# A change to a kernel

A Trainium2 kernel in raw Bass. Each change is traced through the code before it is run; then its result is given, and at the end why.

## The inputs

The reference program's inputs, by name, type and shape:

~~~text
L0_attn_x: float32 [8, 256, 128]
L0_attn_in_w: float32 [256, 128]
L0_attn_in_b: float32 [256]
L0_attn_conv_w: float32 [256, 1, 4]
L0_attn_conv_b: float32 [256]
L0_attn_xp_w: float32 [32, 256]
L0_attn_xp_b: float32 [32]
L0_attn_out_w: float32 [128, 16]
L0_attn_out_b: float32 [128]
L0_ffn_w1_w: float32 [512, 128]
L0_ffn_w1_s: float32 [512]
L0_ffn_w2_w: float32 [512, 128]
L0_ffn_w2_s: float32 [512]
L0_ffn_h1_w: float32 [512, 512]
L0_ffn_h1_s: float32 [512]
L0_ffn_h2_w: float32 [512, 512]
L0_ffn_h2_s: float32 [512]
L0_ffn_w3_w: float32 [128, 512]
L0_ffn_w3_s: float32 [128]
L1_attn_wq: float32 [128, 1024]
L1_attn_wk: float32 [128, 1024]
L1_attn_wv: float32 [128, 1024]
L1_attn_wo: float32 [1024, 128]
L1_attn_W1: float32 [16, 64, 64]
L1_attn_b1: float32 [16, 1, 64]
L1_attn_theta: float32 [16, 64, 1]
L1_attn_theta_bias: float32 [16, 1, 1]
L1_attn_alpha: float32 [64]
L1_attn_gamma: float32 [16, 1, 64]
L1_attn_beta: float32 [16, 1, 64]
L1_ffn_gate_w: float32 [8, 128]
L1_ffn_gate_b: float32 [8]
L1_ffn_w1: float32 [8, 128, 512]
L1_ffn_b1: float32 [8, 512]
L1_ffn_w2: float32 [8, 512, 128]
L1_ffn_b2: float32 [8, 128]
L1_ffn_sw1: float32 [128, 512]
L1_ffn_sb1: float32 [512]
L1_ffn_sw2: float32 [512, 128]
L1_ffn_sb2: float32 [128]
~~~

## The kernel

This version passes the check below. Parts that the changes do not touch are left out, as marked.

~~~python
import itertools
from contextlib import ExitStack
import concourse.bass as bass
from concourse import mybir
F32 = mybir.dt.float32
F32R = mybir.dt.float32r
U32 = mybir.dt.uint32
ALU = mybir.AluOpType
ACT = mybir.ActivationFunctionType
AX_X = mybir.AxisListType.X
P = 128
BATCH, SEQ, D = 8, 256, 128
TOK = BATCH * SEQ
NB = 512
NBLK = TOK // NB
# ... lines 16 to 21 left out
NH, HD, CH = 16, 64, 64
NCH = SEQ // CH
NQ = NH // 2
QD = NQ * HD
EXP = 8
NE = EXP + 1
NT = TOK // P
# ... lines 29 to 34 left out
for _name, _n in (("in_b", DC), ("conv_w", DC * TAPS), ("conv_b", DC), ("w1_s", KC), ("w2_s", KC),
                  ("h1_s", KC), ("h2_s", KC), ("w3_s", 1), ("out_b", 1), ("gamma", NQ), ("beta", NQ),
                  ("b1", NE * KC), ("sb2", 1), ("theta", 2 * NQ), ("alpha", 1), ("inv_index", 1),
# ... lines 38 to 49 left out
def build(nc, a, out):
    with ExitStack() as ctx:
# ... lines 52 to 56 left out
        def signal(name, per):
            s = Signal(sem(name), per)
            credited.append(s)
# ... lines 60 to 78 left out
        wo = sb("wo", [P, NQ, D])
# ... lines 80 to 85 left out
        acc = sb("acc", [P, TOK])
        b1t = sb("b1t", [P, QUADS * 4 * KC])
        pos = sb("pos", [P, 2 * NT], U32)
# ... lines 89 to 92 left out
        row_no = sb("row_no", [P, NT])
# ... lines 94 to 120 left out
        xkT = cut(NQ * NB).rearrange("p (q n) -> p q n", q=NQ)
        xqT = cut(NQ * NB).rearrange("p (q n) -> p q n", q=NQ)
        hid = cut(KC * NB).rearrange("p (f n) -> p f n", f=KC)
        hidt = cut(2 * KC * P).rearrange("p (b f t) -> p b f t", b=2, f=KC)
        eta_all = cut(NT * NH)
# ... lines 126 to 131 left out
        def squares(p, n=HD):
            return sq[:, p * NQ * WIDE:(p + 1) * NQ * WIDE].rearrange("p (q d) -> p q d", d=WIDE)[:, :, 0:n]
# ... lines 134 to 146 left out
        xtok = wtile[:, :].rearrange("p w a n -> p (w a n)")[:, 0:NT * ROW].rearrange("p (j d) -> p j d", d=ROW)
        wk_f, wq_f, wv_f = sq2[:, :], sq[:, 0:NH * HD], wst[:, :, :].rearrange("p b n -> p (b n)")
        route = scratch[:, 0:NT * (NH + EXP)].rearrange("p (j w) -> p j w", j=NT)
# ... lines 150 to 158 left out
        rows, steps, ends, tiles, bases = (acc[:, 1536 + n:1536 + n + w] for n, w in (
            (0, 4 * QUADS), (64, NT), (80, EXP), (88, EXP), (96, EXP)))
        expert_of, posf = acc[:, 1664:1664 + 4 * QUADS], sq2[:, 768:768 + 2 * NT]
        matched = acc[:, 1728:1728 + 4 * QUADS * EXP]
        share = small[:, 256:256 + 2 * NT]
# ... lines 164 to 174 left out
        comb_dram = nc.dram_tensor("comb_dram", (NT * EXP, P), F32, kind="Internal").ap()
# ... lines 176 to 219 left out
        r_pe, r_act, r_dve = sem("r_pe"), sem("r_act"), sem("r_dve")
# ... lines 221 to 234 left out
        t_dma = sem("t_dma")
# ... lines 236 to 247 left out
        def take_slot(key, s, v):
            slots.append((key, s, v))
# ... lines 250 to 268 left out
            take_slot(("w3", i, 0), a_res.sem, a_res.at(i, 1))
            take_slot(("out", i, 0), a_res.sem, a_res.at(i, 2))
            if i == 0:
                take_slot(("prep", 0, 0), p_dve, 3)
            if i == 2:
                for p in range(2):
                    take_slot(("wt", 0, p), w_t, p + 1)
        slot_no = {k: n for n, (k, _, _) in enumerate(slots)}
        last_slot = {n % 7: (s, v) for n, (_, s, v) in enumerate(slots)}
        def slot_bank(*key):
            return bank(2) if key == ("norm", 1, NBLK - 1) else bank(slot_no[key] % 7)
        RING0 = 4
        ring = []
        def ring_pair(kind, i, c, who):
            ring.extend(((kind, i, (c, p)), who) for p in range(2))
        def ring_each(kind, i, who):
            ring.extend(((kind, i, q), who) for q in range(NQ))
# ... lines 286 to 293 stand in the diff
        def section_after(step):
# ... lines 295 to 303 stand in the diff
            return range(at + min(a, n), at + min(z, n))
        def ring_tiles(steps):
            for k in steps:
                if k == 0:
                    ring.append((("qt", 0, 0), r_act))
                if k >= 2:
                    ring.append((("y", k - 2, 0), r_act))
                if (k + 1) % 4 == 0 and k + 1 < TILES:
                    ring.append((("qt", (k + 1) // 4, 0), r_act))
# ... lines 313 to 321 stand in the diff
                ring_pair("v", i - 1, 2, r_act)
            ring_tiles(steps_of(i, 0, 0, 3))
            ring_pair("t", i, 1, r_act)
            if i == 0:
                ring_shared(0)
                ring_shared(1)
            ring_tiles(steps_of(i, 0, 3, 9))
            ring_pair("w", i, 0, r_dve)
            ring_pair("kt", i, 1, r_act)
            if i:
# ... lines 332 to 357 stand in the diff
                ring_pair("t", i + 1, 0, r_act)
            ring_tiles(steps_of(i, 3, 4, 9))
            ring_pair("w", i, 3, r_dve)
        ring_pair("v", NBLK - 1, 2, r_act)
        ring_pair("v", NBLK - 1, 3, r_act)
        ring_no = {k: n for n, (k, _) in enumerate(ring)}
        taken_no = {}
        for s in (r_act, r_dve):
            taken_no.update({k: n + 1 for n, k in enumerate(k for k, who in ring if who is s)})
        def ring_bank(key):
            return RING0 + ring_no[key] % 3
        def by_parity(t, p):
            return t[:, :].rearrange("p (q h d) -> p h q d", h=2, d=HD)[:, p]
        def heads_of(t):
            return t.rearrange("p (h q d) -> p h q d", h=2, d=HD)
        def half_of(t, b):
            return t[64 * b:64 * b + 64, QD:2 * QD]
# ... lines 375 to 378 left out
        def over_d(t):
            return t.unsqueeze(2).to_broadcast([P, NQ, HD])
        def qd(t):
            return t.rearrange("p (q d) -> p q d", q=NQ)
# ... lines 383 to 386 left out
        def _(sp):
# ... lines 388 to 428 left out
            def comb_of(i):
                if i:
                    sp.wait_ge(t_out.sem, t_out.at(i - 1, 1))
                sp.dma_start(combT[:, :].rearrange("e (j t) -> e j t", t=P),
                             comb_by_e[:, i * NCH:(i + 1) * NCH, :]).then_inc(b_cld.sem, 16)
# ... lines 434 to 439 left out
            def weights_in(k):
                if k >= WBUF:
                    sp.wait_ge(r_pe, ring_no["y", k - WBUF, 0] + 1)
                e = sp.value_load(tile_e[0:1, k:k + 1], min_val=0, max_val=EXP - 1)
                sp.dma_start(wbuf(k)[:, 0], a["mw1"][:, bass.ds(e, 1), :]).then_inc(w_ld[k % WBUF], 16)
                sp.dma_start(wbuf(k)[:, 1].rearrange("p (k d) -> p k d", d=D),
                             a["mw2"].rearrange("p (e k) d -> p e k d", k=KC)[:, bass.ds(e, 1)])\
                    .then_inc(w_ld[k % WBUF], 16)
            comb_of(0)
            sp.wait_ge(b_bias, 1)
            for i in range(NBLK):
                sp.wait_ge(x_st[i], 16)
            sp.dma_start(acc[:, :], x_dram).then_inc(x_ld, 16)
            sp.wait_ge(b_tile, 1)
            sp.wait_ge(x_sc, 2 * NT * 16)
            slots_in(0)
            for k in range(WBUF):
                weights_in(k)
            slots_in(1)
            for k in range(TILES):
                n = k // 4
                if k + WBUF < TILES:
# ... lines 462 to 469 stand in the diff
                sp.wait_ge(y_sc[m], 16 * len(range(m, TILES, 8)))
            for b in range(NBLK):
                sp.dma_start(got[:, b].rearrange("p (j s) d -> p j s d", s=2),
                             ys_dram[SLOTS + 2 * NB * b:SLOTS + 2 * NB * (b + 1)].rearrange("(j p s) d -> p j s d", p=P, s=2))\
                    .then_inc(g_ld[b], 16)
            for i in range(NBLK):
                if i == 0:
                    sp.wait_ge(r_dve, taken_no["fin", i, 0])
                elif i + 1 < NBLK:
                    sp.wait_ge(f_add, i)
                else:
                    sp.wait_ge(t_res.sem, t_res.at(i, 1))
                sp.dma_start(out[:, i * NB:(i + 1) * NB], acc[:, i * NB:(i + 1) * NB]).then_inc(t_dma, 16)
            sp.wait_ge(t_dma, NBLK * 16)
        @block.gpsimd
        def _(pool):
            pool.memset(eps_ln[:, 0:1], LN_EPS).then_inc(eps_set, 1)
# ... lines 487 to 519 left out
            def split_tokens(i):
                pool.tensor_copy(xb_s[:, 0], xn[:, i * NB:(i + 1) * NB]).then_inc(b_xs.sem, 1)
                pool.wait_ge(b_xs.sem, b_xs.at(i, 1))
                pool.tensor_tensor(xb_s[:, 1], xn[:, i * NB:(i + 1) * NB], xb_s[:, 0],
                                   ALU.subtract).then_inc(b_xs.sem, 1)
                pool.tensor_scalar(xb_t[:, 0], xn[:, i * NB:(i + 1) * NB], 1.0, None, ALU.add).then_inc(b_xs.sem, 1)
                pool.wait_ge(b_xs.sem, b_xs.at(i, 3))
                pool.tensor_scalar(x_less[:, :], xb_t[:, 0], 1.0, None, ALU.subtract).then_inc(b_xs.sem, 1)
                pool.wait_ge(b_xs.sem, b_xs.at(i, 4))
                pool.tensor_tensor(xb_t[:, 1], xn[:, i * NB:(i + 1) * NB], x_less[:, :],
                                   ALU.subtract).then_inc(b_xs.sem, 1)
# ... lines 531 to 538 left out
            def rows_out(count):
                for _ in range(count):
                    s, j = divmod(moved[0], NT)
                    moved[0] += 1
                    if j == 0:
                        if s:
                            pool.wait_ge(x_sc, NT * 16)
                            tagged(pool.tensor_scalar(xtok[:, :, D:D + 1], row_of[:, 0:NT].unsqueeze(2), 1.0, None, ALU.add))
                        else:
                            pool.wait_ge(z_st, 16)
                            pool.wait_ge(b_pos, 1)
                            pool.wait_ge(r_act, taken_no["x", 0, 3])
                            tagged(pool.tensor_tensor(xtok[:, :, D:D + 1], row_no[:, :].unsqueeze(2),
                                                      posf[:, 0:NT].unsqueeze(2), ALU.subtract))
                            tagged(pool.tensor_tensor(row_of[:, 0:NT], row_no[:, :], posf[:, NT:2 * NT],
                                                      ALU.subtract))
                        tagged(pool.tensor_copy(xtok[:, :, D + 1:ROW], share[:, s * NT:(s + 1) * NT].unsqueeze(2)))
                        pool.wait_ge(x_tag, 5 if s else 3)
                    pool.indirect_dma_start(xs_dram, bass.IndirectOffsetOnAxis(
                        ap=pos[:, s * NT + j:s * NT + j + 1], axis=0), xtok[:, j, :], None).then_inc(x_sc, 16)
            def slot_tags(n):
                pool.wait_ge(xg_ld[n % 2], 16 * (n // 2 + 1))
                pool.tensor_tensor(row_of[:, 4 * n:4 * n + 4], xg[:, n % 2, :, D], place_no[:, 4 * n:4 * n + 4],
                                   ALU.add).then_inc(b_tag, 1)
                pool.wait_ge(b_tag, 3 * n + 1)
                pool.tensor_copy(slot_row[:, 4 * n:4 * n + 4], row_of[:, 4 * n:4 * n + 4]).then_inc(b_tag, 1)
                pool.tensor_copy(slot_share[:, 4 * n:4 * n + 4], xg[:, n % 2, :, D + 1]).then_inc(b_tag, 1)
            def rows_back(k):
                pool.wait_ge(b_tag, 3 * (k // 4 + 1))
                pool.wait_ge(r_act, taken_no["y", k, 0])
                pool.indirect_dma_start(ys_dram, bass.IndirectOffsetOnAxis(ap=slot_row[:, k:k + 1], axis=0),
# ... lines 570 to 580 stand in the diff
            split_tokens(0)
            spreads(1, 2)
            spreads(1, 3)
            for i in range(NBLK):
                for c in range(NCH):
                    for p in range(2):
                        pool.wait_ge(z_ve.sem, z_ve.at(i, 2 * c + p + 1))
                        pool.tensor_tensor(small[:, 16 + 8 * p:24 + 8 * p], small[:, 8 * p:8 * p + 8],
                                           small[:, 384:392], ALU.pow).then_inc(z_r.sem, 1)
                    if i == 0 and c == 0:
                        pool.wait_ge(b_eta, 1)
# ... lines 592 to 603 stand in the diff
        @block.tensor
        def _(pe):
            def open_slot(*key):
                n = slot_no[key]
                if n >= 7:
                    _, s, v = slots[n - 7]
                    pe.wait_ge(s, v)
                return slot_bank(*key)
            def centre(turn, i):
                n = norm_no[turn, i]
                if n:
                    pe.wait_ge(ln_out.sem, ln_out.at(n - 1, 1))
                if turn:
                    pe.wait_ge(a_res.sem, a_res.at(i, 2))
                elif i:
                    pe.wait_ge(ld_xr, 3 * 16)
                else:
                    pe.wait_ge(ld_x, 32)
                pe.matmul(bank(7), mat(M_CENTER), x_sb[:, blk(i)], start=True, stop=True).then_inc(ln_centred, 1)
            def squares_mean(turn, i):
                if (turn, i) == (1, NBLK - 1):
                    pe.wait_ge(*last_slot[2])
# ... lines 626 to 633 left out
            def spread_over(turn, i):
                pe.wait_ge(ln_dg, norm_no[turn, i] + 1)
                pe.matmul(slot_bank("norm", turn, i), mat(M_MEAN), lsq, start=True, stop=True).then_inc(ln_bc, 1)
# ... lines 637 to 647 left out
            def folded_weights():
                pe.wait_ge(ld_c, CLOADS)
                to = open_slot("prep", 0, 0)
                for q in range(NQ):
                    pe.matmul(to[:, 0:P], wqT[:, q], wo[:, q], start=(q == 0), stop=(q == NQ - 1))
                for q in range(NQ):
                    pe.matmul(to[:, P:P + 1], wo[:, q], col("beta", q), start=(q == 0), stop=(q == NQ - 1))
                for q in range(NQ):
# ... lines 656 to 667 left out
            spread_over(0, 0)
            for i in range(NBLK):
# ... lines 670 to 693 left out
                spread_over(*ahead_of[0])
                to = [open_slot("h2", i, m) for m in range(KC)]
                for k in range(KC):
# ... lines 697 to 706 left out
                    if k == 1 and i == NBLK - 1:
                        pe.wait_ge(ln_out.sem, ln_out.at(norm_no[1, i - 1], 1))
                        pe.wait_ge(p_dve, PREP)
                        gates(open_slot("gate", 0, 0), 0, NT - NCH)
# ... lines 711 to 717 left out
                if len(ahead_of) == 2:
                    spread_over(*ahead_of[1])
# ... lines 720 to 729 left out
            def free(kind, i, which):
                n = ring_no[kind, i, which]
                if n >= 3:
                    k, who = ring[n - 3]
                    pe.wait_ge(who, taken_no[k])
                else:
                    pe.wait_ge(*last_slot[RING0 + n])
# ... lines 737 to 741 left out
            def project_keys(i, a=0, z=NQ):
                pe.wait_ge(b_xs.sem, b_xs.at(i, 2))
                for q in range(a, z):
                    product(free("k", i, q), lambda s: wk[:, s, q * P:(q + 1) * P],
                            lambda s: xb_s[:, s]).then_inc(r_pe, 1)
            def project_queries(i):
                for q in range(NQ):
                    product(free("q", i, q), lambda s: wq[:, s, q * P:(q + 1) * P],
                            lambda s: xb_s[:, s]).then_inc(r_pe, 1)
            def project_targets(i, c):
                for p in range(2):
                    to = free("t", i, (c, p))
                    pe.wait_ge(b_xs.sem, b_xs.at(i, 5))
                    product(to, lambda s: xb_t[:, s, c * P:(c + 1) * P],
                            lambda s: wt[:, s, p * QD:(p + 1) * QD]).then_inc(r_pe, 1)
            def turn(kind, i, c, pair):
                for s in range(2):
# ... lines 759 to 761 left out
                    mm.then_inc(r_pe, 1)
# ... lines 763 to 767 left out
            def shared_up(i, a=0, z=KC):
                pe.wait_ge(ld_s, 16)
                for f in range(a, z):
                    pe.matmul(free("su", i, f), sw1[:, f * P:(f + 1) * P], xn[:, i * NB:(i + 1) * NB],
                              start=True, stop=True).then_inc(r_pe, 1)
            def shared_down(i):
                if i:
                    pe.wait_ge(s_in, i)
                pe.wait_ge(r_act, taken_no["su", i, KC - 1])
                pe.wait_ge(ld_m, 16)
                pe.matmul(bank(7), wqo[:, :], xn[:, i * NB:(i + 1) * NB], start=True, stop=False, skip_group_check=True)
                for f in range(KC):
                    mm = pe.matmul(bank(7), sw2[:, f], hid[:, f], start=False, stop=(f == KC - 1),
                                   skip_group_check=True)
                mm.then_inc(s_out, 1)
            def slots_turned(n):
# ... lines 784 to 787 left out
                mm.then_inc(r_pe, 1)
            def tile_up(k):
# ... lines 790 to 796 left out
                mm.then_inc(r_pe, 1)
            def tile_down(k):
# ... lines 799 to 803 left out
                mm.then_inc(r_pe, 1)
# ... lines 805 to 815 left out
            def through(to, x, w, i, c, done, first):
                if not first:
                    pe.wait_ge(r_dve, taken_no["w", i, (c if done is q_pe else c - 1, 1)])
                pe.wait_ge(z_bias, 4 * (biased[0] + biased[2]))
                for p in range(2):
                    for q in range(NQ):
# ... lines 822 to 837 left out
            def key_bias(i, c):
                if c:
                    pe.wait_ge(z_es.sem, z_es.at(i, 2 * c))
                else:
                    pe.wait_ge(z_xh.sem, z_xh.before(i, 2 * NCH))
                bias(0, esum if c else e_init)
            def keys_through(i, c):
                if c:
                    through(0, xkT, lambda r, b, q: wst[r, b, q * HD:(q + 1) * HD], i, c, z_pe, False)
                else:
                    pe.wait_ge(r_act, taken_no["k", i, NQ - 1])
                    through(0, xkT, lambda r, b, q: w_init[r, q * HD:(q + 1) * HD], i, c, z_pe, True)
# ... lines 850 to 855 left out
            def queries_through(i, c):
                if c == 0:
                    pe.wait_ge(r_act, taken_no["q", i, NQ - 1])
                through(2, xqT, lambda r, b, q: wst[r, b, q * HD:(q + 1) * HD], i, c, q_pe, False)
            def updates(i, c):
# ... lines 861 to 863 left out
                for b in range(BPB):
                    for q in range(NQ):
# ... lines 866 to 872 left out
                    mm.then_inc(r_pe, 1)
# ... lines 874 to 880 left out
            def project_rest(i, a, z):
                pe.wait_ge(r_act, taken_no["v", i, (z - 1, 1)])
                for q in range(NQ):
                    mm = pe.matmul(bank(7)[:, a * P:z * P], wo[:, q], xqT[:, q, a * P:z * P], start=False,
                                   stop=(q == NQ - 1),
# ... lines 886 to 894 left out
            def routed_out(b):
                if b:
                    pe.wait_ge(z_xh.sem, z_xh.at(NBLK - 1, 2 * NCH - 2 + b))
                    routed_rows(bank(b - 1), b, True).then_inc(f_pe, 1)
                else:
                    routed_rows(free("fin", b, 0), b, True).then_inc(r_pe, 1)
            def tokens_turned(g):
                to = free("x", 0, g)
                for n in range(4):
                    mm = pe.transpose(to[:, n * P:(n + 1) * P], xn[:, (4 * g + n) * P:(4 * g + n + 1) * P],
                                      mat(M_IDENT))
                mm.then_inc(r_pe, 1)
            def ranks():
                pe.wait_ge(b_mask, 1)
                pe.matmul(bank(2)[:, 0:P], lower, mask, start=True, stop=False)
                pe.matmul(bank(2)[:, 0:P], all_ones, ahead, start=False, stop=True)
                pe.matmul(bank(2)[:, P:P + EXP], all_ones, within.rearrange("p (e j) -> p e j", e=EXP)[:, :, NT - 1],
                          start=True, stop=True).then_inc(b_rank, 1)
            def shares_turned():
                pe.wait_ge(b_comb, 1)
# ... lines 915 to 934 stand in the diff
                    shares_turned()
                key_bias(i, c + 1)
                keys_through(i, c + 1)
            for i in range(NBLK):
                turn_keys(i, 0)
                if i:
                    project_out(i - 1)
                    query_bias(i - 1, NCH - 1)
                    turn_queries(i - 1, 2)
                    queries_through(i - 1, NCH - 1)
                tiles(steps_of(i, 0, 0, 3))
                project_targets(i, 1)
                if i == 0:
                    shared_up(0, 0, 2)
                    ranks()
                    shared_up(0, 2, KC)
                    shared_up(1, 0, 2)
                    shared_down(0)
                    shared_up(1, 2, KC)
                    shared_down(1)
                tiles(steps_of(i, 0, 3, 9))
                to_next(i, 0)
                turn_keys(i, 1)
                if i:
                    project_rest(i - 1, 0, 3)
                query_bias(i, 0)
                if i:
                    turn_queries(i - 1, 3)
                tiles(steps_of(i, 1, 0, 1))
                if i:
# ... lines 965 to 990 stand in the diff
                tiles(steps_of(i, 3, 0, 1))
                query_bias(i, 2)
# ... lines 993 to 1000 stand in the diff
                    project_keys(i + 1)
                    tiles(steps_of(i, 3, 3, 4))
                    project_targets(i + 1, 0)
                    key_bias(i + 1, 0)
                    keys_through(i + 1, 0)
                tiles(steps_of(i, 3, 4, 9))
                updates(i, 3)
            query_bias(NBLK - 1, 3)
            turn_queries(NBLK - 1, 2)
            queries_through(NBLK - 1, 3)
            routed_rows(bank(7), NBLK - 1, False)
            project_rest(NBLK - 1, 2, 3)
            turn_queries(NBLK - 1, 3)
            project_rest(NBLK - 1, 3, NCH)
        @block.scalar
        def _(act):
            def squared(turn, i):
# ... lines 1018 to 1020 left out
            def spread_in(turn, i):
                n = norm_no[turn, i]
                act.wait_ge(ln_bc, n + 1)
                act.activation(lsq, slot_bank("norm", turn, i), ACT.Copy).then_inc(ln_rb, 1)
            def gates_in(n, a, z):
                act.wait_ge(b_gz, n)
                act.activation(route[:, a:z], route[:, a:z], ACT.Tanh, scale=0.5).then_inc(b_th, 1)
# ... lines 1028 to 1030 left out
            spread_in(0, 0)
            act.wait_ge(ld_small, 16)
            act.wait_ge(pads_set, 1)
            for i in range(NBLK):
# ... lines 1035 to 1052 left out
                spread_in(*ahead_of[0])
# ... lines 1054 to 1070 left out
                if i == NBLK - 1:
                    gates_in(1, 0, NT - NCH)
# ... lines 1073 to 1076 left out
                if len(ahead_of) == 2:
                    spread_in(*ahead_of[1])
# ... lines 1079 to 1083 left out
            def take(kind, i, which):
                act.wait_ge(r_pe, ring_no[kind, i, which] + 1)
                return bank(ring_bank((kind, i, which)))
            def keys_in(i, a=0, z=NQ):
                for q in range(a, z):
                    src = take("k", i, q)
                    if i and q == 0:
                        act.wait_ge(r_pe, ring_no["kt", i - 1, (NCH - 1, 1)] + 1)
                    act.activation(xkT[:, q], src, ACT.Copy).then_inc(r_act, 1)
            def queries_in(i):
                for q in range(NQ):
# ... lines 1095 to 1097 left out
            def keys_by_token(i, c):
                for p in range(2):
                    src = take("kt", i, (c, p))
                    if c or i:
                        act.wait_ge(r_pe, ring_no["w", i if c else i - 1, ((c or NCH) - 1, 1)] + 1)
# ... lines 1103 to 1108 left out
            def key_squares(i, c):
                for p in range(2):
                    act.wait_ge(z_pe.sem, z_pe.at(i, 2 * c + p + 1))
                    act.wait_ge(z_eg.sem, z_eg.at(i, 2 * c) if c else z_eg.before(i, 2 * NCH))
                    act.activation(squares(p), qd(bank(p)), ACT.Square, scale=0.125).then_inc(z_sq.sem, 1)
# ... lines 1114 to 1118 left out
            def shared_in(i):
                act.wait_ge(s_out, i + 1)
                act.activation(shared(i), bank(7), ACT.Copy).then_inc(s_in, 1)
            def shared_gelus(i, a=0, z=KC):
                if i and a == 0:
                    act.wait_ge(s_out, i)
                for f in range(a, z):
                    act.activation(hid[:, f], take("su", i, f), ACT.Gelu,
                                   bias=col("b1", EXP * KC + f)).then_inc(r_act, 1)
            def slots_back(n):
                src = take("qt", n, 0)
                if n >= 2:
                    act.wait_ge(r_pe, ring_no["mu", 4 * n - 5, 0] + 1)
                act.activation(xgT[:, n % 2], src, ACT.Copy).then_inc(r_act, 1)
            def tile_gelus(k):
# ... lines 1134 to 1136 left out
                if k >= 2:
                    act.wait_ge(r_pe, ring_no["y", k - 2, 0] + 1)
# ... lines 1139 to 1157 left out
                        slots_back((k + 1) // 4)
                    if k < TILES:
                        tile_gelus(k)
            def targets_in(i, c):
                for p in range(2):
                    src = take("t", i, (c, p))
                    if i == 0 and c < 2:
                        for j in range(2):
                            act.wait_ge(x_st[2 * c + j], 16)
                    if c >= 2:
                        act.wait_ge(z_eg.sem, z_eg.at(i, 2 * c - 2))
                    else:
                        act.wait_ge(z_eg.sem, z_eg.before(i, 2 * NCH - 2 + 2 * c))
                    act.activation(ttok[:, c % 2, p * QD:(p + 1) * QD], src, ACT.Copy).then_inc(r_act, 1)
            def tokens_in(g):
                act.activation(xtok[:, 4 * g:4 * g + 4, 0:D], take("x", 0, g).rearrange("p (t d) -> p t d", d=D),
                               ACT.Copy).then_inc(r_act, 1)
            act.wait_ge(a_w3.sem, a_w3.at(NBLK - 1, 1))
# ... lines 1176 to 1188 stand in the diff
                    queries_turned(i - 1, 2)
                if i:
                    query_squares(i - 1, NCH - 1)
                tiles(steps_of(i, 0, 0, 3))
                targets_in(i, 1)
                if i == 0:
                    shared_gelus(0)
                    shared_gelus(1)
                    shared_in(0)
                    shared_in(1)
                tiles(steps_of(i, 0, 3, 9))
                if i == 0:
                    act.wait_ge(b_ct, 1)
                    act.activation(combT_all, bank(3)[:, 3 * P:4 * P], ACT.Copy).then_inc(b_ctc, 1)
                key_squares(i, 1)
                keys_by_token(i, 1)
                if i:
                    queries_turned(i - 1, 3)
                tiles(steps_of(i, 1, 0, 1))
                queries_in(i)
                if i == 0:
# ... lines 1210 to 1231 stand in the diff
                tiles(steps_of(i, 3, 0, 1))
# ... lines 1233 to 1238 stand in the diff
                    targets_in(i + 1, 0)
                    key_squares(i + 1, 0)
                tiles(steps_of(i, 3, 4, 9))
            queries_turned(NBLK - 1, 2)
            query_squares(NBLK - 1, 3)
            queries_turned(NBLK - 1, 3)
        @block.vector
        def _(dve):
            tt, ts, stt = dve.tensor_tensor, dve.tensor_scalar, dve.scalar_tensor_tensor
            def deviations(turn, i):
                dve.wait_ge(ln_var, norm_no[turn, i] + 1)
                ts(dev[:, 0:4], slot_bank("norm", turn, i)[:, 0:4], LN_EPS, None, ALU.add).then_inc(ln_sd, 1)
            def diagonals(turn, i):
                dve.wait_ge(ln_rs, norm_no[turn, i] + 1)
                for j in range(NB // P):
                    ins = ts(lsq[:, j * P:(j + 1) * P], mat(M_IDENT), dev[:, j:j + 1], float(P), ALU.mult, ALU.mult)
                ins.then_inc(ln_dg, 1)
# ... lines 1256 to 1275 left out
            def scaled_weights():
                for q in range(NQ):
# ... lines 1278 to 1287 left out
                step(ts(steps, rows[:, 0:NT], 1.0, float(P), ALU.subtract, ALU.mult))
# ... lines 1289 to 1291 left out
                step(ts(row_no[:, :], place_no[:, 0:NT], 2.0, float(SLOTS), ALU.mult, ALU.add))
            def centred_states():
                step(dve.tensor_reduce(pstat[:, 0:NQ], qd(w_init[:, :]), AX_X, ALU.add))
                step(ts(pstat[:, 0:NQ], pstat[:, 0:NQ], 1.0 / HD, None, ALU.mult))
                step(tt(qd(w_init[:, :]), qd(w_init[:, :]), over_d(pstat[:, 0:NQ]), ALU.subtract))
# ... lines 1297 to 1329 left out
            for i in range(NBLK):
# ... lines 1331 to 1352 left out
                if i == NBLK - 1:
                    dve.wait_ge(p_pool, P_POOL)
                    scores(1, slot_bank("gate", 0, 0), 0, NT - NCH)
# ... lines 1356 to 1369 left out
                if i == NBLK - 1:
                    best_two(1, 0, NT - NCH)
# ... lines 1372 to 1395 left out
            def take(kind, i, which):
                dve.wait_ge(r_pe, ring_no[kind, i, which] + 1)
                return bank(ring_bank((kind, i, which)))
            def key_variances(i, c):
                ve = small[:, 0:16]
                for p in range(2):
                    h = ve[:, 8 * p:8 * p + 8]
                    dve.wait_ge(z_sq.sem, z_sq.at(i, 2 * c + p + 1))
                    dve.tensor_reduce(h, squares(p, HD + 1), AX_X, ALU.add).then_inc(z_ve.sem, 1)
# ... lines 1405 to 1428 left out
            def add_routed(i):
                dve.wait_ge(t_res.sem, t_res.at(i, 1))
                o = by_batch(acc[:, i * NB:(i + 1) * NB])
                if i:
                    dve.wait_ge(f_pe, i)
                    tt(o, by_chunk(bank(i - 1)), o, ALU.add).then_inc(f_add, 1)
                else:
                    tt(o, by_chunk(take("fin", i, 0)), o, ALU.add).then_inc(r_dve, 1)
            def weights(i, c):
                for b in range(BPB):
                    tt(wst[:, b], (w_init[:, :] if c == 0 else wst[:, b]), take("w", i, (c, b)),
                       ALU.subtract).then_inc(r_dve, 1)
# ... lines 1441 to 1444 left out
            def gradients(i, c, past):
# ... lines 1446 to 1500 left out
                a = along(0)
                after(b)
                b = summed(1, 1)
                after(a)
                a = less_along(0)
                after(b)
                b = along(1)
                after(max(a, m))
                a = less_mean(0)
                after(b)
                b = less_along(1)
                after(a)
                dve.wait_ge(z_ce, i * NCH + c + 1)
                stepped(0)
                after(max(b, n))
                b = less_mean(1)
                totalled(0)
# ... lines 1518 to 1525 stand in the diff
            both_hot = sq2[:, 4 * P:6 * P].rearrange("p (s j e) -> p s j e", s=2, e=EXP)
            first, second = both_hot[:, 0], both_hot[:, 1]
            placed = acc[:, 256:512]
            nos = col("expert_no", 0, EXP)
            for n, hot in ((0, first), (1, second)):
                ins = tt(hot, nos.unsqueeze(1).to_broadcast([P, NT, EXP]),
                         idf[:, :, n:n + 1].to_broadcast([P, NT, EXP]), ALU.is_equal)
            link(ins)
            link(tt(mask.rearrange("p (e j) -> p j e", e=EXP), first, second, ALU.add))
            link(dve.tensor_tensor_scan(within, ahead, mask, 0.0, ALU.mult, ALU.add))
            tt(ahead, within, mask, ALU.subtract).then_inc(b_mask, 1)
            link(tt(tsum, t3[:, :, 0:1], t3[:, :, 1:2], ALU.add))
            link(ts(tsum, tsum, TOPK_EPS, None, ALU.add))
            link(dve.reciprocal(tsum, tsum))
            share_of = share.rearrange("p (s j) -> p j s", s=2)
            link(tt(share_of, t3[:, :, 0:2], tsum.to_broadcast([P, NT, 2]), ALU.mult))
            def by_expert(t):
# ... lines 1543 to 1546 left out
            link(tt(by_expert(full), per_expert(bank(2)[:, P:P + EXP], NT),
                    steps.unsqueeze(1).to_broadcast([P, EXP, NT]), ALU.is_gt))
# ... lines 1549 to 1551 left out
            link(stt(by_expert(slot), per_expert(bases, NT), float(P), by_expert(bank(2)[:, 0:P]), ALU.mult, ALU.add))
# ... lines 1553 to 1560 left out
            def shared_out():
                comb = comb_all.rearrange("p (j e) -> p j e", e=EXP)
                c1 = c1_all.rearrange("p (j e) -> p j e", e=EXP)
                tt(comb, first, share_of[:, :, 0:1].to_broadcast([P, NT, EXP]), ALU.mult)
                link(tt(c1, second, share_of[:, :, 1:2].to_broadcast([P, NT, EXP]), ALU.mult))
# ... lines 1566 to 1585 left out
            for i in range(NBLK):
                for c in range(NCH):
                    past = (i, c - 1) if c else (i - 1, NCH - 1)
                    older = (i, c - 2) if c >= 2 else (i - 1, NCH - 2 + c)
                    if older[0] >= 0:
                        normalise_queries(*older)
                    if i == 0 and c == 1:
                        tile_products(0, 1)
                    gradients(i, c, past)
                    if i == 0 and c == 0:
                        shared_out()
                        tile_experts()
                    if i == 0 and c == 1:
                        tile_products(2, 3)
                    if i == 0 and c == 2:
                        tile_biases()
                    if i == 0 and c == 3:
                        add_shared(0)
                        add_shared(1)
                    if i == 1 and c == 0:
                        add_shared(2)
# ... lines 1607 to 1614 stand in the diff
                    if past[0] >= 0 and c < NCH - 1:
                        query_variances(*past)
                    if c == 1 and i:
# ... lines 1618 to 1623 stand in the diff
            normalise_queries(NBLK - 1, 3)
            finish(NBLK - 1)
def kernel(**v):
    import numpy as np
    import concourse.bacc as bacc
    from concourse.bass_utils import run_bass_kernel_spmd as run
    v = {k: np.ascontiguousarray(x) for k, x in v.items()}
    def A(n):
        return v["L0_attn_" + n]
    def M(n):
        return v["L0_ffn_" + n]
    def T(n):
        return v["L1_attn_" + n]
    def E(n):
        return v["L1_ffn_" + n]
    f = np.float32
    def chunks(w, n):
        return w.reshape(n, P, -1).transpose(1, 0, 2)
# ... lines 1642 to 1646 left out
    packed = {
# ... lines 1648 to 1652 left out
        "gamma": T("gamma").reshape(NQ, P).T, "beta": T("beta").reshape(NQ, P).T,
# ... lines 1654 to 1657 left out
        "theta_bias": np.broadcast_to(T("theta_bias").reshape(NQ, 2).T.reshape(1, NH), (P, NH)),
# ... lines 1659 to 1665 left out
    th = T("theta").reshape(NQ, 2, HD)
    for q in range(NQ):
# ... lines 1668 to 1676 left out
    arrays = {
# ... lines 1678 to 1681 left out
        "wq": T("wq"), "wk": T("wk"), "wv": T("wv"), "wo": chunks(T("wo"), NQ),
        "wqT": chunks(T("wq").T, NQ) , "wkT": chunks(T("wk").T, NQ) ,
        "gamma_row": T("gamma").reshape(NH * HD), "beta_row": T("beta").reshape(NH * HD),
        "w_init": T("W1").reshape(NQ, P, HD).transpose(1, 0, 2).reshape(P, QD),
# ... lines 1686 to 1700 left out
~~~

## The check

Each version is built for the chip and then run in the instruction-level simulator with its race detector on. The run must end, and the outputs must be finite and agree with the reference within bounds. A version can fail by a data race, a semaphore race, a deadlock, NaN or inf, wrong values, a read of memory that it has not written, or a refusal by the build. The simulator fills memory that was never written with NaN and refuses most reads of bytes that still belong to an earlier tile.

## Change 1, to the kernel above

~~~diff
--- before.py
+++ after.py
@@ -286,8 +286,8 @@
         def ring_shared(i):
             ring.extend((("su", i, f), r_act) for f in range(KC))
         TILES = 4 * QUADS - 1
-        STEPS = {(0, 3): 6, (1, 0): 5, (1, 1): 1, (1, 2): 5, (1, 3): 4,
-                 (2, 0): 5, (2, 1): 1, (2, 2): 5, (2, 3): 4, (3, 0): 5}
+        STEPS = {(1, 0): 6, (1, 1): 1, (1, 2): 6, (1, 3): 4,
+                 (2, 0): 5, (2, 1): 1, (2, 2): 6, (2, 3): 4, (3, 0): 5, (3, 2): 3}
         assert sum(STEPS.values()) == TILES + 2
         def steps_before(i, c):
             return sum(n for at, n in STEPS.items() if at < (i, c))
@@ -295,9 +295,10 @@
             return min(at for at in itertools.product(range(NBLK), range(NCH)) if steps_before(*at) > step)
         tags_at, scatters_at = {}, {}
         for n in range(QUADS):
-            tags_at.setdefault(max((0, 3), section_after(4 * n - 6)), []).append(n)
+            tags_at.setdefault(max((1, 0), section_after(4 * n - 6)), []).append(n)
         for k in range(TILES):
-            scatters_at.setdefault(section_after(k + 2), []).append(k)
+            late = k + 2 >= steps_before(NBLK - 1, 2)
+            scatters_at.setdefault((NBLK - 1, 2) if late else section_after(k + 2), []).append(k)
         assert max(STEPS.values()) < 8
         def steps_of(i, c, a, z):
             n, at = STEPS.get((i, c), 0), steps_before(i, c)
@@ -313,9 +314,8 @@
                 if k < TILES:
                     ring.append((("mu", k, 0), r_act))
         ring_each("k", 0, r_act)
-        ring.extend((("x", 0, g), r_act) for g in range(3))
         ring_pair("t", 0, 0, r_act)
-        ring.append((("x", 0, 3), r_act))
+        ring.extend((("x", 0, g), r_act) for g in range(4))
         for i in range(NBLK):
             ring_pair("kt", i, 0, r_act)
             if i:
@@ -332,26 +332,26 @@
                 ring_pair("v", i - 1, 3, r_act)
             ring_tiles(steps_of(i, 1, 0, 1))
             ring_each("q", i, r_act)
-            if i == 0:
-                ring_shared(2)
             ring_tiles(steps_of(i, 1, 1, 9))
             ring_pair("t", i, 2, r_act)
             ring_pair("w", i, 1, r_dve)
             ring_pair("kt", i, 2, r_act)
-            if i == 0:
-                ring_shared(3)
             ring_tiles(steps_of(i, 2, 0, 1))
             ring_pair("v", i, 0, r_act)
             ring_tiles(steps_of(i, 2, 1, 4))
+            if i == 0:
+                ring_shared(2)
             ring_pair("t", i, 3, r_act)
-            if i == NBLK - 1:
-                ring.append((("fin", 0, 0), r_dve))
             ring_tiles(steps_of(i, 2, 4, 9))
             ring_pair("w", i, 2, r_dve)
             ring_pair("kt", i, 3, r_act)
             ring_tiles(steps_of(i, 3, 0, 1))
             ring_pair("v", i, 1, r_act)
             ring_tiles(steps_of(i, 3, 1, 3))
+            if i == 0:
+                ring_shared(3)
+            if i == NBLK - 1:
+                ring.append((("fin", 0, 0), r_dve))
             if i + 1 < NBLK:
                 ring_each("k", i + 1, r_act)
                 ring_tiles(steps_of(i, 3, 3, 4))
@@ -462,8 +462,8 @@
                     weights_in(k + WBUF)
                 if k % 4 == 0 and n + 2 < QUADS:
                     slots_in(n + 2)
-                if k in (15, 31):
-                    comb_of(1 if k == 15 else 2)
+                if k in (11, 27):
+                    comb_of(1 if k == 11 else 2)
             comb_of(3)
             sp.wait_ge(s_add, NBLK)
             for m in range(8):
@@ -570,11 +570,14 @@
                                         ybuf[:, k // 4 % 2, k % 4], None).then_inc(y_sc[k % 8], 16)
             def rows(i, c):
                 if i == 0:
-                    rows_out((12, 12, 8, 0)[c])
+                    rows_out((12, 12, 6, 2)[c])
                 for n in tags_at.get((i, c), ()):
                     slot_tags(n)
                 for k in scatters_at.get((i, c), ()):
                     rows_back(k)
+            def next_tokens(i):
+                pool.wait_ge(r_pe, ring_no["t", i, (NCH - 1, 1)] + 1)
+                split_tokens(i + 1)
             for n in range(2, 6):
                 spreads(*norms[n])
             pool.wait_ge(ln_out.sem, ln_out.at(norm_no[1, 0], 1))
@@ -592,12 +595,13 @@
                     pool.wait_ge(z_r.sem, z_r.at(i, 2 * c + 2))
                     pool.tensor_tensor(small[:, 64:80], small[:, 16:32],
                                        eta_all[:, (i * NCH + c) * NH:(i * NCH + c + 1) * NH], ALU.mult).then_inc(z_ce, 1)
+                    if i == 0 and c == NCH - 2:
+                        next_tokens(i)
                     rows(i, c)
                     if c == NCH - 1:
                         query_deviations(i, c - 1)
-                    if c == NCH - 2 and i + 1 < NBLK:
-                        pool.wait_ge(r_pe, ring_no["t", i, (NCH - 1, 1)] + 1)
-                        split_tokens(i + 1)
+                    if c == NCH - 2 and 0 < i < NBLK - 1:
+                        next_tokens(i)
                     if c < NCH - 1 and (c or i):
                         query_deviations(*((i, c - 1) if c else (i - 1, NCH - 1)))
             query_deviations(NBLK - 1, NCH - 1)
@@ -915,20 +919,20 @@
                 pe.transpose(bank(3)[:, 3 * P:4 * P], comb_all, mat(M_IDENT)).then_inc(b_ct, 1)
             project_keys(0, 0, 3)
             centre(1, NBLK - 1)
-            project_keys(0, 3, NQ)
+            project_keys(0, 3, 6)
             squares_mean(1, NBLK - 1)
-            for g in range(3):
-                tokens_turned(g)
+            project_keys(0, 6, NQ)
+            for p in range(2):
+                pe.wait_ge(*last_slot[p])
+            key_bias(0, 0)
+            spread_over(1, NBLK - 1)
+            keys_through(0, 0)
             project_targets(0, 0)
-            spread_over(1, NBLK - 1)
             pe.wait_ge(ln_out.sem, ln_out.at(norm_no[1, NBLK - 1], 1))
             pe.wait_ge(*last_slot[3])
             gates(bank(3), NT - NCH, NT)
-            tokens_turned(3)
-            for p in range(2):
-                pe.wait_ge(*last_slot[p])
-            key_bias(0, 0)
-            keys_through(0, 0)
+            for g in range(4):
+                tokens_turned(g)
             def to_next(i, c):
                 updates(i, c)
                 if i == 0 and c == 0:
@@ -965,26 +969,21 @@
                     project_rest(i - 1, 3, NCH)
                 project_queries(i)
                 queries_through(i, 0)
-                if i == 0:
-                    shared_up(2)
-                    shared_down(2)
                 tiles(steps_of(i, 1, 1, 9))
                 project_targets(i, 2)
                 to_next(i, 1)
                 turn_keys(i, 2)
-                if i == 0:
-                    shared_up(3)
                 tiles(steps_of(i, 2, 0, 1))
                 query_bias(i, 1)
                 turn_queries(i, 0)
                 queries_through(i, 1)
                 tiles(steps_of(i, 2, 1, 4))
+                if i == 0:
+                    shared_up(2)
+                    shared_down(2)
                 project_targets(i, 3)
-                if i == 0:
-                    shared_down(3)
                 if i == NBLK - 1:
                     project_out(i)
-                    routed_out(0)
                 tiles(steps_of(i, 2, 4, 9))
                 to_next(i, 2)
                 turn_keys(i, 3)
@@ -993,8 +992,12 @@
                 turn_queries(i, 1)
                 queries_through(i, 2)
                 tiles(steps_of(i, 3, 1, 3))
+                if i == 0:
+                    shared_up(3)
+                    shared_down(3)
                 if i == NBLK - 1:
                     project_rest(i, 0, 2)
+                    routed_out(0)
                     routed_out(1)
                     routed_out(2)
                 if i + 1 < NBLK:
@@ -1176,13 +1179,12 @@
             keys_in(0, 0, 3)
             squared(1, NBLK - 1)
             keys_in(0, 3, NQ)
-            for g in range(3):
+            spread_in(1, NBLK - 1)
+            key_squares(0, 0)
+            targets_in(0, 0)
+            gates_in(2, NT - NCH, NT)
+            for g in range(4):
                 tokens_in(g)
-            targets_in(0, 0)
-            spread_in(1, NBLK - 1)
-            tokens_in(3)
-            gates_in(2, NT - NCH, NT)
-            key_squares(0, 0)
             for i in range(NBLK):
                 keys_by_token(i, 0)
                 if i:
@@ -1210,22 +1212,18 @@
                     act.wait_ge(c_st, 16)
                     act.wait_ge(x_tag, 3)
                 query_squares(i, 0)
-                if i == 0:
-                    shared_gelus(2)
-                    shared_in(2)
                 tiles(steps_of(i, 1, 1, 9))
                 targets_in(i, 2)
                 key_squares(i, 2)
                 keys_by_token(i, 2)
-                if i == 0:
-                    shared_gelus(3)
                 tiles(steps_of(i, 2, 0, 1))
                 queries_turned(i, 0)
                 query_squares(i, 1)
                 tiles(steps_of(i, 2, 1, 4))
+                if i == 0:
+                    shared_gelus(2)
+                    shared_in(2)
                 targets_in(i, 3)
-                if i == 0:
-                    shared_in(3)
                 tiles(steps_of(i, 2, 4, 9))
                 key_squares(i, 3)
                 keys_by_token(i, 3)
@@ -1233,6 +1231,9 @@
                 queries_turned(i, 1)
                 query_squares(i, 2)
                 tiles(steps_of(i, 3, 1, 3))
+                if i == 0:
+                    shared_gelus(3)
+                    shared_in(3)
                 if i + 1 < NBLK:
                     keys_in(i + 1)
                     tiles(steps_of(i, 3, 3, 4))
@@ -1518,8 +1519,8 @@
                 after(b)
                 stepped(1)
                 totalled(1)
+            key_variances(0, 0)
             scores(2, bank(3), NT - NCH, NT)
-            key_variances(0, 0)
             best_two(2, NT - NCH, NT)
             t3 = top.rearrange("p (j e) -> p j e", e=EXP)
             link(dve.tensor_copy(idf, at_idx[:, :, 0:2]))
@@ -1607,8 +1608,6 @@
                         add_shared(3)
                     if (i, c) == (NBLK - 1, NCH - 1):
                         normalise_queries(NBLK - 1, 2)
-                    if i == NBLK - 1 and c == 2:
-                        add_routed(0)
                     if c == NCH - 1 and i + 1 < NBLK:
                         key_variances(i + 1, 0)
                     weights(i, c)
@@ -1618,6 +1617,7 @@
                         finish(i - 1)
                     if c < NCH - 1:
                         key_variances(i, c + 1)
+            add_routed(0)
             add_routed(1)
             add_routed(2)
             query_variances(NBLK - 1, 3)
~~~

### Trace

1. Hunks in diff order.
 - STEPS redistributes the expert-tile steps, now (1,0) to (3,2). `tags_at` and `scatters_at` follow, with a `late` clause.
 - The ring list (banks 4..6, semaphores r_pe, r_act, r_dve) moves x after t, moves su 2 and su 3 later, and moves `fin` from section (3,2) to section (3,3).
 - SP: `comb_of` at k = 11 and 27 (combT, b_cld).
 - Pool: `rows_out` counts (12,12,6,2), and `next_tokens` (xb_s, xb_t) comes earlier for block 0.
 - PE: the opening sequence, the shared calls and `routed_out(0)` move.
 - ACT: matching moves.
 - DVE: `key_variances(0, 0)` comes before `scores(2, ...)`, and `add_routed(0)` moves behind the main loop.

2. Step counts. The new values are 6+1+6+4+5+1+6+4+5+3 = 41, and the old ones were also 41, so TILES = 39 and QUADS = 10. The step ranges are (1,0) 0-5, (1,1) 6, (1,2) 7-12, (1,3) 13-16, (2,0) 17-21, (2,1) 22, (2,2) 23-28, (2,3) 29-32, (3,0) 33-37, (3,2) 38-40. The largest is 6, under the asserted 8. `section_after(40)` needs `steps_before` > 40, which (3,3) gives, so `min` has an element.

3. Can a scatter wait for its own tile for ever? `late` holds for k+2 >= 38, so k = 36, 37, 38 scatter in (3,2). Pool `rows_back(38)` waits `taken_no["y", 38, 0]`. Steps 38 to 40 sit in `steps_of(3,2,0,1)` and `steps_of(3,2,1,4)`. Between them PE only needs the v(3,0) pair. That rests on `normalise_queries(3,0)`, which DVE runs first in (3,2), with deviations that Pool made in (3,1). Nothing there needs Pool past `rows(3,2)`, so it closes. `rows_back` also needs `b_tag`: tag 9 is at `section_after(30)` = (3,0), before k = 36, and tag 2 is at (1,1), before k = 8 at (1,3).

4. Can SP reach each combT load in time? At k = 11 SP has passed the wait on y 11, which is step 13, in (1,3). Block 1's `project_out` is in (2,0). At k = 27 the step is 29, in (2,3), and `project_out(2)` is in (3,0). Leaving k = 15 would have meant step 17, in (2,0), behind `project_out(1)`, so the new constant fits. The reader lines of combT are left out.

5. Opening order. Ring: k 0..7, t(0,0) pair, x 0..3. PE: keys in the parts 0-3, 3-6, 6-8, then `project_targets(0, 0)`, then `tokens_turned` 0..3. ACT: `keys_in`, `targets_in(0, 0)`, `tokens_in` 0..3. All three agree. `gates_in(2)` waits b_gz from DVE `scores(2)`. DVE now runs `key_variances(0, 0)` first, which needs `key_squares(0, 0)`. ACT issues that before `gates_in`, and PE issues `keys_through(0, 0)` before the gate matmul. No cycle appears. Whether sq still holds the staged `wq_f` at that moment depends on lines left out.

6. Block 0 shared work. Ring: su 2 after `ring_tiles(2,1,4)` and before t(0,3). PE and ACT place it identically. su 3 stands after `ring_tiles(3,1,3)` in all three. `shared_down(3)` waits s_in 3, given by `shared_in(2)`. The r_act consumers therefore keep ring order.

7. Pool block 0. `rows_out` sums to 32 = 2*NT, and j == 0 of s = 1 falls at item 16, in c = 1, as before. `next_tokens(0)` waits for t(0,3,1). PE reaches it without the remaining row scatters: the ACT wait `x_tag` 3 is met by the first rows_out(12). Closed.

8. The r_dve consumers. `taken_no` numbers the keys of each semaphore in ring order:
 `taken_no.update({k: n + 1 for n, k in enumerate(k for k, who in ring if who is s)})`
 The keys on r_dve are the w pairs (2 for each of 16 sections) and fin. New ring order in (3,3): fin is appended before `ring_pair("w", i, 3, r_dve)`. Fifteen w pairs precede it, so fin = 31, w(3,3,0) = 32, w(3,3,1) = 33.

9. Does DVE increment in that order? The old call `add_routed(0)` stood in (3,2) before `weights(i, c)`, giving fin 29 and w(3,2) 30 and 31, which matched the old ring. The new call stands after both loops. So DVE runs `weights(3, 3)` first. b = 0 raises r_dve from 30 to 31, b = 1 to 32, and only `tt(o, by_chunk(take("fin", i, 0)), o, ALU.add).then_inc(r_dve, 1)` raises it to 33. The numbering and the increments disagree: value 31 is the first weights update, not the fin addition.

10. Who trusts 31? SP for i = 0 does `sp.wait_ge(r_dve, taken_no["fin", i, 0])`, which is 31, then `sp.dma_start(out[:, i * NB:(i + 1) * NB], acc[:, ...])` on acc[:, 0:512]. `add_routed(0)` reads and writes `acc[:, i * NB:(i + 1) * NB]`, the same 512 columns. Could an earlier SP wait close this? Before it stand s_add, the y_sc waits and the issue of the got loads. None is given by `add_routed(0)`. The DMA may start once `weights(3,3)` b = 0 is finished, while b = 1 and the addition are still ahead on DVE. The DMA read and the DVE write are unordered.

11. The PSUM side. With fin at ring place n, w(3,3) takes n+1 and n+2, and v(3,(2,0)) takes n+3, hence the same bank, n mod 3. `free` for it waits `taken_no` of fin on r_dve, again 31. PE `turn_queries(NBLK - 1, 2)` can thus write that bank while `add_routed(0)` has yet to read it. Its data comes from `normalise_queries(NBLK - 1, 2)`, which runs before `weights(3, 3)`, so that input gives no later order. The Trainium skill's PSUM page says that a TensorE write and a VectorE access to one bank and quadrant at once are a collision and that nothing arbitrates them.

12. Does the mismatch lock up first? `through` in `queries_through(3,3)` waits taken_no w(3,3,1) = 33, now given by `add_routed(0)`. That needs r_pe for fin, issued by `routed_out(0)` earlier in (3,3), and t_res(0,1), long past. PE program order puts `turn_queries(3, 2)` before that wait and it needs only 31. So the run goes on, and no deadlock follows from this. All r_dve increments come from DVE in one order, so no rival increments meet a wait.

13. Weighing. The ring, step and shared moves agree across the engines except for fin. The swap of fin and w(3,3) leaves two accesses unordered on every schedule: the output DMA against the acc addition, and the PE write to the ring bank against the fin read. Wrong output values could follow, but the unordered access is met first with the detector on. The forecast is a data race near the end of block 3; the unseen sq staging order is a lesser doubt.

Verdict before the run: it fails with a data race (chance of passing: 4 in 100).

### Result

The version failed with a data race.

~~~text
RaceCondition: Single-core race (core 0)
READ(acc) without proper synchronization with prior op WRITE(acc) which is DVE instruction #753, but this READ is only synchronized with DVE instructions through #751. The current op is SDMA packets on HWDGE queue of SP (qSPDynamicHW) engines 0,1,2,3,4,5,6,7,8,9,10,11,12,13,14,15 (#135 on engine 0).
Prior Instruction I-8017 : DVE TensorTensor wait:S[r_pe]>=295 out=[dt.float32@acc_set:[[2048, 128], [1, 512]]] in=[dt.float32@ps_set+2048:[[4096, 128], [64, 2], [128, 4], [1, 64]], dt.float32@acc_set:[[2048, 128], [1, 512]]] op=AluOpType.add  update:S[r_dve]++1
Current Instruction I-806 :  SP DMACopy wait:S[r_dve]>=31 out=[dt.float32@out_set:[[2048, 128], [1, 512]]] in=[dt.float32@acc_set:[[2048, 128], [1, 512]]] queue=qSPDynamicHW mode=Copy oob_is_err=True cce_op=AluOpType.bypass single_packet=False ant_dge_precooked=True  update:S[t_dma]+=16
~~~

## Trying a fix

Steps 8 to 10 found this fault. The reading DMA I-806 is SP's output copy of block 0, and its r_dve>=31 is fin's number. I-8017, DVE #753, is the fin addition, which makes the count 33; #751 is the first update of `weights(3, 3)`.

~~~diff
--- before.py
+++ after.py
@@ -1609,4 +1609,5 @@
                     if (i, c) == (NBLK - 1, NCH - 1):
                         normalise_queries(NBLK - 1, 2)
+                        add_routed(0)
                     if c == NCH - 1 and i + 1 < NBLK:
                         key_variances(i + 1, 0)
@@ -1618,5 +1619,4 @@
                     if c < NCH - 1:
                         key_variances(i, c + 1)
-            add_routed(0)
             add_routed(1)
             add_routed(2)
~~~

The addition again raises r_dve to 31, before w(3,3) raises it to 32 and 33, so the output DMA and the bank's reuse by v(3,(2,0)) wait for it. DVE now waits for fin before `weights(3, 3)`; in the printed lines PE reaches `routed_out(0)` without those updates, and Pool's last scatters are in (3,2). A cycle through left-out lines or a later hidden race remains a small risk. Chance of passing: 90 in 100.

The patched version passed the check.

The run confirms that the patch cures the fault: SP's wait and the reuse of the bank now follow the addition. It was not run on a chip. One line of the change is given up, the place of `add_routed(0)` behind the loop. The later ring place of `fin` stays. No other printed `r_dve` consumer is out of order.

## Why change 1 failed

The deciding rule comes from the code: a wait for a number of `taken_no` covers a consumer only if that consumer's increment is among the first that many. Before the change, `add_routed(0)` stood before `weights(i, c)` in (3,2), and `fin` before w(3,2) in the ring.

A chip would be exposed too (not run): the Trainium skill's architecture overview says that engines synchronize only through semaphores and calls unsynchronized access to the same memory a real hazard. The output DMA could read acc before the addition.

The trace in hindsight. Steps 8 to 10 decided it.

Step 3 is false in "PE only needs the v(3,0) pair": `queries_through(i, 1)` also waits on `r_dve` for w(3,(1,1)). Its no-deadlock result stands.

Step 12 is false in "it needs only 31": v(3,(2,1)) takes ring place n+4, so it waits for w(3,(3,0)), value 32. In the failing version the second weight update gives it, still before the addition.

The PSUM hazard of step 11 is not named by the message; the patched version lacks it, since there 31 is the addition.

Step 5 left the staging in sq open on omitted lines; the patched version keeps that order, and the check accepts it.

To carry over. When a consumer that increments a shared counting semaphore is moved, list that engine's increments in program order and compare them one by one with the order the wait values are numbered in, then check every waiter of a value that changed owner.
